# A change to a kernel

A Trainium2 kernel in raw Bass. Each change is traced through the code before it is run; then its result is given, and at the end why.

## The inputs

From the reference program:

~~~python
kernel_name = 'mk_prb_d1_jaxref_r8_7d2ec1'
~~~

The reference program's inputs, by name, type and shape:

~~~text
L0_attn_x: float32 [8, 512, 256]
L0_attn_Wq: float32 [256, 2048]
L0_attn_Wk: float32 [256, 512]
L0_attn_Wv: float32 [256, 512]
L0_attn_Wo: float32 [2048, 256]
L0_ffn_SU_ug: float32 [256]
L0_ffn_SU_dp: float32 [1024]
L0_ffn_Wscale_ug: float32 [2048]
L0_ffn_Wscale_dp: float32 [256]
L0_ffn_W_up: float32 [1024, 256]
L0_ffn_W_gate: float32 [1024, 256]
L0_ffn_W_down: float32 [256, 1024]
~~~

## The kernel

This version passes the check below. Parts that the changes do not touch are left out, as marked.

~~~python
import concourse.bass as bass
from concourse import mybir
from contextlib import ExitStack
def attention_and_ffn_block(
    nc: bass.Bass,
    x: bass.AP,
    wq: bass.AP,
    wk: bass.AP,
    wv: bass.AP,
    wo: bass.AP,
    su_in: bass.AP,
    su_mid: bass.AP,
    scale_gate_up: bass.AP,
    scale_down: bass.AP,
    w_gate_up: bass.AP,
    w_down: bass.AP,
    cos: bass.AP,
    sin: bass.AP,
    hadamard: bass.AP,
    identity: bass.AP,
    out: bass.AP,
):
# ... lines 23 to 25 left out
    ALU = mybir.AluOpType
    ACT = mybir.ActivationFunctionType
    AX = mybir.AxisListType
    P = 128
    BATCH, T, C = x.shape
    NH, NKV, D = 32, 8, 64
    HALF = D // 2
    REP = NH // NKV
    CT = C // P
    TT = T // P
    F = w_down.shape[0]
    FT = F // P
    STEPS = NKV * TT
    EPS = 1e-5
    MASKED = -3.0e38
    KV_PER_TILE = P // HALF
    SIDES = NKV // KV_PER_TILE
    ROPE_JOBS = [("k", 0), ("q", 0), ("q", 1), ("q", 2), ("q", 3), ("q", 4), ("k", 1), ("q", 5), ("q", 6), ("q", 7)]
    JOBS = len(ROPE_JOBS)
    K_STACKED = 4 * 16
    Q_STACKED = REP * 4 * 16
    def job(kind, n):
        return ROPE_JOBS.index((kind, n))
    NEXT = 1
    LAST_SLOT = STEPS + 2
    ROPE_SLOTS = {("q", 4, 0): (3, 4, 7, 8), ("k", 1, 0): (8, 9, 10, 11), ("q", 5, 0): (12, 13, 14, 15),
                  ("q", 6, 0): (16, 17, 18, 19), ("q", 7, 0): (20, 21, 22, 23), ("k", 0, NEXT): (28, 29, 30, 31)}
    NORM_SLOT = 24
    def rope_jobs(n, stage):
        return [what for what, slots in ROPE_SLOTS.items() if slots[stage] == n]
    def fillers(n):
        found = []
        if n < TT - 1:
            found.append(("v", 0, n + 1, 0))
        for part in range(2):
            found += [(kind, m, part, ahead) for kind, m, ahead in rope_jobs(n, part)]
        if n in (STEPS, STEPS + 1):
            found.append(("q", 0, n - STEPS, NEXT))
        if n >= TT + 2 and n % TT >= 2:
            found.append(("wo", n // TT - 1, n % TT - 2, 0))
        if n == NORM_SLOT + 1:
            found += [("x", 0, c, NEXT) for c in range(CT)]
        return found
    FIRST_USES = [("x", 0, 0, 0), ("x", 0, 1, 0), ("k", 0, 0, 0), ("k", 0, 1, 0), ("q", 0, 0, 0), ("q", 0, 1, 0)]
    USES = []
    HIDDEN_AFTER = {0: [0, 1], 1: [2, 3], 2: [4, 5], 3: [6, 7]}
    for n in range(4):
        for j in HIDDEN_AFTER[n]:
            if n and j == HIDDEN_AFTER[n][0]:
                USES += [("q", n, 0, 0), ("gate", j, 0, 0), ("q", n, 1, 0), ("up", j, 0, 0)]
            else:
# ... lines 77 to 81 left out
    NUSES = len(USES)
    assert NUSES % 2 == 0 and len(set(USES)) == NUSES
    def place(turn, *what):
        if turn is None:
            u = FIRST_USES.index(what)
            return u % 2, u + 1
        u = USES.index(what)
        return u % 2, len(FIRST_USES) + turn * NUSES + u + 1
    def first(row):
        return type(row) is int
    def masks_upto(n):
        return 2 * (n + 1) - (n // TT + 1)
    MASKS = masks_upto(STEPS - 1)
    def stacked(b, g, semaphores, each):
        return semaphores[g % 2], (b * (NKV // 2) + g // 2 + 1) * each
    ctx = ExitStack()
    with ctx:
        def sb(name, shape, dt=fp32):
            return ctx.enter_context(nc.sbuf_tensor(name, shape, dt))
        def sem(name):
            return ctx.enter_context(nc.semaphore(name))
# ... lines 103 to 110 left out
        ident = sb("ident", [P, P])
        later_key = sb("later_key", [P, REP, P], i8)
        masked = sb("masked", [P, 1])
        su_in_sb = sb("su_in_sb", [P, CT])
# ... lines 115 to 123 left out
        xt_p = [sb(f"xt_{s}", [P, CT, T], f32r) for s in ("hi", "lo")]
        v_sb = sb("v_sb", [P, TT, NKV * D])
        prod = sb("prod", [P, 4, T])
        with ExitStack() as prologue:
            wq_stage = prologue.enter_context(nc.sbuf_tensor("wq_stage", [P, CT, NH * D], fp32))
            gu_stage = prologue.enter_context(nc.sbuf_tensor("gu_stage", [P, CT, 2 * F], fp32))
            down_stage = prologue.enter_context(nc.sbuf_tensor("down_stage", [P, FT * C], fp32))
        qy = sb("qy", [P, 2, 2, 2, T], f32r)
        q_stack = sb("q_stack", [P, 2, REP, T], f32r)
        k_stack = sb("k_stack", [P, 2, 2, T], f32r)
        ky = sb("ky", [P, 2, 2, T], f32r)
        negmax = sb("negmax", [P, 2, REP])
        rowsum = sb("rowsum", [P, 2, REP])
        rinv = sb("rinv", [P, 2, REP])
        e_sb = sb("e_sb", [P, 2, REP, P])
        pt_sb = sb("pt_sb", [P, REP, P])
        p_cur = sb("p_cur", [P, 2, REP, P])
        p_prev = sb("p_prev", [P, 2, REP, P])
        o_t = sb("o_t", [P, REP // 2, T])
        xn = prod[:, 0:2, :].rearrange("p a (t c) -> p (a t) c", c=C)
        silu_sb = pt_sb[:, :, :].rearrange("p r q -> p (r q)")
        h_sb = [p_cur[:, n, :, :].rearrange("p r q -> p (r q)") for n in range(2)]
# ... lines 146 to 151 left out
        S = ctx.enter_context(nc.psum_tensor("S", [P, 2, 2, 2, 2 * P], fp32))
        TR = ctx.enter_context(nc.psum_tensor("TR", [P, REP, P], fp32))
        O = ctx.enter_context(nc.psum_tensor("O", [P, 512], fp32))
        PROJ = ctx.enter_context(nc.psum_tensor("PROJ", [P, 2, 512], fp32))
        S4 = S[:, :, :, :, :].rearrange("p a b h k -> p (a b) (h k)")
        def s_heads(n, which):
            return S[:, n % 2, :, :, which * P:(which + 1) * P].rearrange("p b h k -> p (b h) k")
        consts_in = sem("consts_in")
        kv_in = sem("kv_in")
        wq_in = [sem("wq_in0"), sem("wq_in1")]
        gu_in = sem("gu_in")
        wd_in = sem("wd_in")
        wo_in = sem("wo_in")
        scales_in = sem("scales_in")
# ... lines 166 to 183 left out
        xt_hi_done = sem("xt_hi_done")
        xt_done = sem("xt_done")
        proj_ready = sem("proj_ready")
        v_done = sem("v_done")
        prod_done = sem("prod_done")
        rotated = sem("rotated")
        rope_hi = sem("rope_hi")
        rope_lo = sem("rope_lo")
        q_stacked = [sem("q_stacked0"), sem("q_stacked1")]
        k_stacked = [sem("k_stacked0"), sem("k_stacked1")]
        silu_done = sem("silu_done")
        h_done = sem("h_done")
        down_done = sem("down_done")
        ffn_added = sem("ffn_added")
# ... lines 198 to 209 left out
        out_stored = sem("out_stored")
        waited = {e: sem(f"waited_{e}") for e in ("sp", "pool", "dve")}
        def wait_apart(eng, name, semaphore, value):
            eng.wait_ge(semaphore, value)
            eng.sem_inc(waited[name], 1)
        block = ctx.enter_context(nc.Block())
        CONSTS = 6
        @block.sync
        def _(sp):
            tiles = lambda w: w.rearrange("(c p) n -> p c n", p=P)
            sp.dma_start(x_in[:, :, :], x[0, :, :].rearrange("(t p) c -> p t c", p=P)).then_inc(x_loaded, 16)
            for a, w in enumerate((wk, wv)):
                sp.dma_start(kv_stage[:, a * CT * NKV * D:(a + 1) * CT * NKV * D].rearrange("p (c n) -> p c n", c=CT),
                             tiles(w)).then_inc(kv_in, 16)
            sp.wait_ge(x_loaded, 16)
            sp.dma_start(gu_stage[:, 0, :], w_gate_up[0:P, :]).then_inc(gu_in, 16)
            sp.wait_ge(kv_in, 32)
            sp.dma_start(gu_stage[:, 1, :], w_gate_up[P:2 * P, :]).then_inc(gu_in, 16)
            sp.dma_start(wd_stage[0].rearrange("p (f c) -> p f c", f=FT),
                         w_down.rearrange("(f p) c -> p f c", p=P)).then_inc(wd_in, 16)
            for n in range(2):
                sp.dma_start(scale_gu_b[n], scale_gate_up[n:n + 1, :].partition_broadcast(P)
                              ).then_inc(scales_in, 16)
            sp.dma_start(scale_d_b, scale_down.partition_broadcast(P)).then_inc(scales_in, 16)
            sp.wait_ge(gu_in, CT * 16)
            for c in range(CT):
                sp.dma_start(wq_stage[:, c, :], wq[c * P:(c + 1) * P, :]).then_inc(wq_in[c], 16)
            sp.wait_ge(wq_in[0], 16)
            sp.dma_start(wo_sb[:, :, :], wo.rearrange("(m p) c -> p m c", p=P)).then_inc(wo_in, 16)
            sp.wait_ge(fold_ready, CT * 4)
            sp.wait_ge(butterfly, 6)
            with sp.Fori(0, BATCH) as b:
                def stack_k(n):
                    side, j = divmod(n, KV_PER_TILE)
                    wait_apart(sp, "sp", rope_lo, b * JOBS + job("k", side) + 1)
                    if n >= 2:
                        wait_apart(sp, "sp", s_ready, b * STEPS + TT * (n - 1))
                    for quad in range(4):
                        sp.dma_start(k_stack[HALF * quad:HALF * (quad + 1), n % 2, :, :].bitcast(fp32),
                                     ky[HALF * j:HALF * (j + 1), quad % 2, :, :].bitcast(fp32)).then_inc(k_stacked[n % 2], 16)
                def stack_q(n):
                    wait_apart(sp, "sp", rope_lo, b * JOBS + job("q", n) + 1)
                    if n >= 2:
                        wait_apart(sp, "sp", s_ready, b * STEPS + TT * (n - 1))
                    for r in range(REP):
                        for quad in range(4):
                            sp.dma_start(q_stack[HALF * quad:HALF * (quad + 1), n % 2, r, :].bitcast(fp32),
                                         qy[HALF * r:HALF * (r + 1), n % 2, quad % 2, quad // 2, :].bitcast(fp32)
                                         ).then_inc(q_stacked[n % 2], 16)
                stack_k(0)
                stack_q(0)
                wait_apart(sp, "sp", acc_init, b + 1)
                sp.dma_start(x_in[:, :, :],
                             x[bass.ds((b + 1) % BATCH, 1), :, :].rearrange("o (t p) c -> p (o t) c", p=P)
                             ).then_inc(x_loaded, 16)
                stack_q(1)
                stack_k(1)
                for n in range(2, NKV):
                    order = (stack_q, stack_k) if n == KV_PER_TILE else (stack_k, stack_q)
                    for stack in order:
                        stack(n)
                wait_apart(sp, "sp", wo_added, (b + 1) * 2 * NKV + 2 * NKV)
                sp.dma_start(out[bass.ds(b, 1), :, :].rearrange("o (t p) c -> p (o t) c", p=P),
                             acc[:, :, :]).then_inc(out_stored, 16)
            sp.wait_ge(x_loaded, 16 * (BATCH + 1))
            sp.wait_ge(out_stored, 16 * (BATCH + 1))
        @block.gpsimd
        def _(pool):
            pool.sem_inc(out_stored, 16)
            nc.gpsimd.memset(masked[:, :], MASKED).then_inc(const_done, 1)
            nc.gpsimd.memset(later_key[:, :, :], 1).then_inc(const_done, 1)
            pool.wait_ge(const_done, 2)
            nc.gpsimd.affine_select(out=later_key[:, :, :], in_=later_key[:, :, :], compare_op=ALU.is_gt,
                                    fill=0.0, base=0, pattern=[[0, REP], [1, P]],
                                    channel_multiplier=-1).then_inc(const_done, 1)
            def rotate(row, kind, n):
                pool.wait_ge(prod_done, row * 2 * JOBS + 2 * job(kind, n) + 2)
                nc.gpsimd.tensor_tensor(prod[:, 0, :], prod[:, 0, :], prod[:, 2, :], ALU.subtract
                                        ).then_inc(rotated, 1)
                nc.gpsimd.tensor_tensor(prod[:, 3, :], prod[:, 3, :], prod[:, 1, :], ALU.add
                                        ).then_inc(rotated, 1)
            rotate(0, "k", 0)
            pool.wait_ge(wd_in, 16)
            pool.wait_ge(w_lo, 1)
            for level in range(3):
                src, dst = wd_stage[level % 2], wd_stage[(level + 1) % 2]
                h = 1 << level
                v_src = src.rearrange("p (a two h c) -> p a two (h c)", two=2, h=h, c=C)
                v_dst = dst.rearrange("p (a two h c) -> p a two (h c)", two=2, h=h, c=C)
                if level:
                    pool.wait_ge(butterfly, 2 * level)
                nc.gpsimd.tensor_tensor(v_dst[:, :, 0, :], v_src[:, :, 0, :], v_src[:, :, 1, :], ALU.add
                                        ).then_inc(butterfly, 1)
                nc.gpsimd.tensor_tensor(v_dst[:, :, 1, :], v_src[:, :, 0, :], v_src[:, :, 1, :], ALU.subtract
                                        ).then_inc(butterfly, 1)
            with pool.Fori(0, BATCH) as b:
                def mask(n):
                    if n >= 2:
                        pool.wait_ge(pv_done, b * STEPS + n - 1)
                    wait_apart(pool, "pool", t_copied, b * STEPS + n + 1)
                    nc.gpsimd.affine_select(out=p_cur[:, n % 2, :, :], in_=pt_sb[:, :, :], compare_op=ALU.is_ge,
                                            fill=0.0, base=0, pattern=[[0, REP], [1, P]],
                                            channel_multiplier=-1).then_inc(p_masked, 1)
                    if n % TT:
                        nc.gpsimd.affine_select(out=p_prev[:, n % 2, :, :], in_=pt_sb[:, :, :],
                                                compare_op=ALU.is_gt, fill=0.0, base=0,
                                                pattern=[[0, REP], [-1, P]],
                                                channel_multiplier=1).then_inc(p_masked, 1)
                rotate(b, "q", 0)
                pool.wait_ge(x_loaded, b * 16 + 16)
                wait_apart(pool, "pool", out_stored, b * 16 + 16)
                nc.gpsimd.tensor_copy(acc[:, :, :], x_in[:, :, :]).then_inc(acc_init, 1)
                for n in range(1, 4):
                    rotate(b, "q", n)
                for n in range(STEPS + 2):
                    if n >= 2:
                        mask(n - 2)
                    for kind, m, ahead in rope_jobs(n, 1):
                        rotate(b + ahead, kind, m)
        @block.scalar
        def _(act):
            act.dma_start(ident[:, :], identity).then_inc(consts_in, 16)
            act.dma_start(had, hadamard.rearrange("s p n -> p s n")).then_inc(consts_in, 16)
            act.dma_start(su_in_sb[:, :], su_in).then_inc(consts_in, 16)
            act.dma_start(su_mid_sb[:, :], su_mid).then_inc(consts_in, 16)
            act.dma_start(cos_sb[:, :], cos).then_inc(consts_in, 16)
            act.dma_start(sin_sb[:, :], sin).then_inc(consts_in, 16)
            def deviation(row):
                act.wait_ge(var_done, row + 1)
                nc.scalar.activation(std[:, :], var_eps[:, :], ACT.Sqrt).then_inc(std_done, 1)
            def load_table(function):
                nc.scalar.activation(spare[:, :], ident[:, 0:1], function)
            def x_high(turn, ahead, c):
                bank, filled = place(turn, "x", 0, c, ahead)
                act.wait_ge(proj_ready, filled)
                nc.scalar.activation(xt_p[0][:, c, :], PROJ[:, bank, :], ACT.Copy).then_inc(xt_hi_done, 1)
            def high(row, kind, n):
                if kind == "q" and n >= 2:
                    act.wait_ge(*stacked(row, n - 2, q_stacked, Q_STACKED))
                if kind == "k" and (n or not first(row)):
                    prior, last = (row, KV_PER_TILE) if n else (row - 1, NKV)
                    for m in (2, 1):
                        act.wait_ge(*stacked(prior, last - m, k_stacked, K_STACKED))
                act.wait_ge(rotated, row * 2 * JOBS + 2 * job(kind, n) + 2)
                y = qy[:, n % 2, :, 0, :] if kind == "q" else ky[:, :, 0, :]
                nc.scalar.activation(y, prod[:, 0:4:3, :], ACT.Copy).then_inc(rope_hi, 1)
            deviation(0)
            act.wait_ge(kv_in, 32)
            nc.scalar.activation(wk_p[0][:, :, :].rearrange("p c n -> p (c n)"), kv_stage[:, 0:CT * NKV * D], ACT.Copy)
            nc.scalar.activation(wv_p[0][:, :, :].rearrange("p c n -> p (c n)"), kv_stage[:, CT * NKV * D:], ACT.Copy
                                 ).then_inc(w_hi, 1)
            x_high(None, 0, 0)
            x_high(None, 0, 1)
            for n in range(CT * 4):
                c, k = divmod(n, 4)
                act.wait_ge(fold_scaled, n + 1)
                nc.scalar.activation(wgu_p[0][:, c, k * 512:(k + 1) * 512], folded[:, n % 2, :], ACT.Copy
                                     ).then_inc(fold_hi, 1)
            for c in range(CT):
                act.wait_ge(wq_in[c], 16)
                nc.scalar.activation(wq_p[0][:, c, :], wq_stage[:, c, :], ACT.Copy, scale=D ** -0.5).then_inc(w_hi, 1)
            high(0, "k", 0)
            with act.Fori(0, BATCH) as b:
                def v_copy(i):
                    bank, filled = place(b, "v", 0, i, 0)
                    act.wait_ge(proj_ready, filled)
                    nc.scalar.activation(v_sb[:, i, :], PROJ[:, bank, :], ACT.Copy).then_inc(v_done, 1)
                def silu(j):
                    bank, filled = place(b, "gate", j, 0, 0)
                    act.wait_ge(proj_ready, filled)
                    if j >= 1:
                        act.wait_ge(h_done, b * FT + j)
                    nc.scalar.activation(silu_sb, PROJ[:, bank, :], ACT.Silu).then_inc(silu_done, 1)
                def exps(n):
                    act.wait_ge(max_done, b * STEPS + n + 1)
                    for r in range(REP):
                        last = nc.scalar.activation(e_sb[:, n % 2, r, :], s_heads(n, 1)[:, r, :], ACT.Exp,
                                                    bias=negmax[:, n % 2, r:r + 1],
                                                    accum_out=rowsum[:, n % 2, r:r + 1])
                    last.then_inc(exp_done, 1)
                def t_copy(n):
                    act.wait_ge(t_ready, b * STEPS + n + 1)
                    if n >= 1:
                        act.wait_ge(p_masked, b * MASKS + masks_upto(n - 1))
                    nc.scalar.activation(pt_sb[:, :, :], TR[:, :, :], ACT.Copy).then_inc(t_copied, 1)
                def o_copy(n):
                    i = n % TT
                    act.wait_ge(pv_done, b * STEPS + n + 1)
                    nc.scalar.activation(o_t[:, :, i * P:(i + 1) * P],
                                         O[:, 0:2 * P].rearrange("p (m q) -> p m q", m=2), ACT.Copy
                                         ).then_inc(o_copied, 1)
                silu(0)
                high(b, "q", 0)
                silu(1)
                for n in range(1, 4):
                    hidden = HIDDEN_AFTER[n]
                    if n == 3:
                        deviation(b + 1)
                    silu(hidden[0])
                    high(b, "q", n)
                    for j in hidden[1:]:
                        silu(j)
                load_table(ACT.Exp)
                v_copy(0)
                for n in range(LAST_SLOT + 1):
                    for kind, m, part, ahead in fillers(n):
                        if kind == "v":
                            v_copy(part)
                        elif kind == "x" and part == 0:
                            x_high(b, ahead, part)
                    if 2 <= n <= STEPS + 1:
                        t_copy(n - 2)
                    if n < STEPS:
                        exps(n)
                    if n == STEPS - 1:
                        load_table(ACT.Silu)
                    for kind, m, part, ahead in fillers(n):
                        if kind == "x" and part == 1:
                            x_high(b, ahead, part)
                    if n >= 3:
                        o_copy(n - 3)
                    for kind, m, ahead in rope_jobs(n, 2):
                        high(b + ahead, kind, m)
        @block.vector
        def _(dve):
            def low(dst, full, high):
                return nc.vector.tensor_tensor(dst, full, high.bitcast(fp32), ALU.subtract)
            def low_scaled(dst, full, high):
                return nc.vector.scalar_tensor_tensor(out=dst, in0=full, scalar=D ** -0.5, in1=high.bitcast(fp32),
                                                      op0=ALU.mult, op1=ALU.subtract)
            dve.sem_inc(wo_added, 2 * NKV)
            dve.wait_ge(consts_in, CONSTS * 16)
            def row_stats(row):
                dve.wait_ge(x_loaded, row * 16 + 16)
                for t in range(TT):
                    last = nc.vector.bn_stats(stats[:, t, :], x_in[:, t, :])
                last.then_inc(stats_done, 1)
                wait_apart(dve, "dve", stats_done, row + 1)
                for t in range(TT):
                    last = nc.vector.bn_aggr(moments[:, t, :], stats[:, t, :])
                last.then_inc(moments_done, 1)
                dve.wait_ge(moments_done, row + 1)
                nc.vector.tensor_scalar(var_eps[:, :], moments[:, :, 1], EPS, None, ALU.add).then_inc(var_done, 1)
            def row_rstd(row):
                dve.wait_ge(std_done, row + 1)
                nc.vector.reciprocal(rstd[:, :], std[:, :]).then_inc(rstd_done, 1)
            def row_normalised(row):
                dve.wait_ge(rstd_done, row + 1)
                for t in range(TT):
                    nc.vector.tensor_scalar(xn[:, t, :], x_in[:, t, :], moments[:, t, 0:1], rstd[:, t:t + 1],
                                            ALU.subtract, ALU.mult).then_inc(xn_done, 1)
            def x_low(turn, row, ahead, c):
                bank, _ = place(turn, "x", 0, c, ahead)
                dve.wait_ge(xt_hi_done, row * CT + c + 1)
                low(xt_p[1][:, c, :], PROJ[:, bank, :], xt_p[0][:, c, :]).then_inc(xt_done, 1)
            def products(turn, row, ahead, kind, n, part):
                j = job(kind, n)
                bank, filled = place(turn, kind, n, part, ahead)
                if part == 0 and (j or not first(row)):
                    dve.wait_ge(rope_lo, row * JOBS + j)
                dve.wait_ge(proj_ready, filled)
                nc.vector.tensor_tensor(prod[:, 3 * part, :], PROJ[:, bank, :], cos_sb[:, :], ALU.mult)
                nc.vector.tensor_tensor(prod[:, 1 + part, :], PROJ[:, bank, :], sin_sb[:, :], ALU.mult
                                        ).then_inc(prod_done, 1)
            def low_half(row, kind, n):
                y = qy[:, n % 2, :, :, :] if kind == "q" else ky[:, :, :, :]
                dve.wait_ge(rope_hi, row * JOBS + job(kind, n) + 1)
                low(y[:, :, 1, :], prod[:, 0:4:3, :], y[:, :, 0, :]).then_inc(rope_lo, 1)
            row_stats(0)
            row_rstd(0)
            row_normalised(0)
            dve.wait_ge(w_hi, 1)
            low(wk_p[1][:, :, :].rearrange("p c n -> p (c n)"), kv_stage[:, 0:CT * NKV * D],
                wk_p[0][:, :, :].rearrange("p c n -> p (c n)"))
            low(wv_p[1][:, :, :].rearrange("p c n -> p (c n)"), kv_stage[:, CT * NKV * D:],
                wv_p[0][:, :, :].rearrange("p c n -> p (c n)")).then_inc(w_lo, 1)
            for c in range(CT):
# ... lines 487 to 493 left out
            def fold_weights(n):
                c, k = divmod(n, 4)
                dve.wait_ge(fold_ready, n + 1)
                if n >= 2:
                    dve.wait_ge(fold_lo, n - 1)
                nc.vector.scalar_tensor_tensor(
                    out=folded[:, n % 2, :], in0=S4[:, n % 4, :], scalar=su_in_sb[:, c:c + 1],
                    in1=scale_gu_b[k // 2][:, (k % 2) * 512:(k % 2 + 1) * 512],
                    op0=ALU.mult, op1=ALU.mult).then_inc(fold_scaled, 1)
            fold_weights(0)
            for n in range(CT * 4):
# ... lines 505 to 507 left out
                dve.wait_ge(fold_hi, n + 1)
                low(wgu_p[1][:, c, k * 512:(k + 1) * 512], folded[:, n % 2, :],
                    wgu_p[0][:, c, k * 512:(k + 1) * 512]).then_inc(fold_lo, 1)
            for c in range(CT):
                dve.wait_ge(w_hi, c + 2)
                low_scaled(wq_p[1][:, c, :], wq_stage[:, c, :], wq_p[0][:, c, :]).then_inc(w_lo, 1)
            low_half(0, "k", 0)
            products(None, 0, 0, "q", 0, 0)
            products(None, 0, 0, "q", 0, 1)
            for n in range(FT // 2):
                dve.wait_ge(fold_ready, CT * 4 + n + 1)
                for k in range(2):
                    last = nc.vector.scalar_tensor_tensor(
# ... lines 521 to 523 left out
            with dve.Fori(0, BATCH) as b:
                def hidden(j):
                    bank, filled = place(b, "up", j, 0, 0)
                    dve.wait_ge(silu_done, b * FT + j + 1)
                    dve.wait_ge(proj_ready, filled)
                    nc.vector.tensor_tensor(h_sb[j % 2], PROJ[:, bank, :], silu_sb, ALU.mult).then_inc(h_done, 1)
                def wo_add(g, part):
                    bank, filled = place(b, "wo", g, part, 0)
                    k = 2 * g + part
                    dve.wait_ge(proj_ready, filled)
                    if k >= 2:
                        dve.wait_ge(wo_added, (b + 1) * 2 * NKV + k - 1)
                    a = acc[:, 2 * part:2 * part + 2, :]
                    nc.vector.tensor_tensor(a, PROJ[:, bank, :].rearrange("p (t c) -> p t c", t=2), a, ALU.add
                                            ).then_inc(wo_added, 1)
                def fold(n):
                    wait_apart(dve, "dve", s_ready, b * STEPS + n + 1)
                    own = s_heads(n, 1)
                    earlier = s_heads(n, 0) if n % TT else masked[:, :].rearrange("p (a k) -> p a k", a=1).to_broadcast([P, REP, P])
                    nc.vector.copy_predicated(own, later_key[:, :, :], earlier).then_inc(s_folded, 1)
                    dve.wait_ge(s_folded, b * STEPS + n + 1)
                    nc.vector.tensor_reduce(negmax[:, n % 2, :], own, axis=AX.X, op=ALU.max, negate=True
                                            ).then_inc(max_done, 1)
                def normalise(n):
                    dve.wait_ge(exp_done, b * STEPS + n + 1)
                    nc.vector.reciprocal(rinv[:, n % 2, :], rowsum[:, n % 2, :]).then_inc(rinv_done, 1)
                    dve.wait_ge(rinv_done, b * STEPS + n + 1)
                    e = e_sb[:, n % 2, :, :]
                    r = rinv[:, n % 2, :].rearrange("p (r o) -> p r o", o=1).to_broadcast([P, REP, P])
                    nc.vector.tensor_tensor(e, e, r, ALU.mult).then_inc(norm_done, 1)
                hidden(0)
                low_half(b, "q", 0)
                hidden(1)
                for n in range(1, 4):
                    products(b, b, 0, "q", n, 0)
                    products(b, b, 0, "q", n, 1)
                    js = HIDDEN_AFTER[n]
                    hidden(js[0])
                    if n == 2:
                        row_stats(b + 1)
                    low_half(b, "q", n)
                    for j in js[1:]:
                        hidden(j)
                dve.wait_ge(down_done, b + 1)
                dve.wait_ge(acc_init, b + 1)
                nc.vector.tensor_tensor(acc[:, :, :], S4[:, :, 0:C], acc[:, :, :], ALU.add).then_inc(ffn_added, 1)
                dve.wait_ge(ffn_added, b + 1)
                for n in range(LAST_SLOT + 1):
                    if n < STEPS:
                        fold(n)
                    if 1 <= n <= STEPS:
                        normalise(n - 1)
                    if n == 1:
                        row_rstd(b + 1)
                    for kind, m, ahead in rope_jobs(n, 3):
                        low_half(b + ahead, kind, m)
                    if n == NORM_SLOT:
                        dve.wait_ge(rope_lo, b * JOBS + JOBS)
                        row_normalised(b + 1)
                    for kind, m, part, ahead in fillers(n):
                        if kind == "wo":
                            wo_add(m, part)
                        elif kind == "x":
                            x_low(b, b + ahead, ahead, part)
                        elif kind != "v":
                            products(b, b + ahead, ahead, kind, m, part)
                wo_add(NKV - 1, 1)
        @block.tensor
        def _(pe):
            def three(dst, lhs, rhs, first=True, last=True):
                nc.tensor.matmul(dst, lhs[0], rhs[0], start=first, stop=False)
                nc.tensor.matmul(dst, lhs[0], rhs[1], start=False, stop=False)
                return nc.tensor.matmul(dst, lhs[1], rhs[0], start=False, stop=last)
            pe.wait_ge(consts_in, CONSTS * 16)
            def has_read(b, u):
                what, n, part, ahead = USES[u]
                turn = b - 1 if u < 0 else b
                row = turn + ahead
                if what == "wo":
                    return wo_added, (turn + 1) * 2 * NKV + 2 * n + part + 1
# ... lines 604 to 612 left out
            def bank(turn, *what):
                if turn is None:
                    u = FIRST_USES.index(what)
                    if u >= 4:
                        pe.wait_ge(prod_done, u - 3)
                    elif u >= 2:
                        pe.wait_ge(xt_done, u - 1)
                else:
                    u = USES.index(what)
                    pe.wait_ge(*has_read(turn, u - 2))
                return PROJ[:, u % 2, :]
            def transposed_x(turn, row, ahead, c):
                dst = bank(turn, "x", 0, c, ahead)
                for t in range(TT):
                    pe.wait_ge(xn_done, row * TT + t + 1)
                    last = nc.tensor.transpose(dst[:, t * P:(t + 1) * P], xn[:, t, c * P:(c + 1) * P], ident[:, :])
                last.then_inc(proj_ready, 1)
            def project(turn, row, ahead, kind, n, part):
                w = wq_p if kind == "q" else wk_p
                col = (2 * n + part) * P
                dst = bank(turn, kind, n, part, ahead)
                pe.wait_ge(xt_done, row * CT + CT)
                for c in range(CT):
                    last = three(dst, [a[:, c, col:col + P] for a in w], [a[:, c, :] for a in xt_p],
                                 c == 0, c == CT - 1)
                last.then_inc(proj_ready, 1)
            for c in range(CT):
                transposed_x(None, 0, 0, c)
            def first_heads(kind, parts_split):
                pe.wait_ge(w_lo, parts_split)
                for part in range(2):
                    project(None, 0, 0, kind, 0, part)
# ... lines 645 to 656 left out
            for n in range(FT // 2):
                pe.wait_ge(fold_scaled, CT * 4 - 3 + n)
                nc.tensor.matmul(S4[:, n, :], had[:, 0, :], wd_stage[1][:, n * 512:(n + 1) * 512],
                                 start=True, stop=True).then_inc(fold_ready, 1)
            pe.wait_ge(fold_lo, CT * 4)
            pe.wait_ge(wd_done, FT // 2)
            pe.wait_ge(wo_in, 16)
            with pe.Fori(0, BATCH) as b:
                def values(i):
                    dst = bank(b, "v", 0, i, 0)
                    for c in range(CT):
                        last = three(dst, [a[:, c, i * P:(i + 1) * P] for a in xt_p], [a[:, c, :] for a in wv_p],
                                     c == 0, c == CT - 1)
                    last.then_inc(proj_ready, 1)
                def hidden(name, j):
                    col = (2 * j + (name == "up")) * P
                    dst = bank(b, name, j, 0, 0)
                    for c in range(CT):
                        last = three(dst, [a[:, c, col:col + P] for a in wgu_p], [a[:, c, :] for a in xt_p],
                                     c == 0, c == CT - 1)
                    last.then_inc(proj_ready, 1)
                def down(j):
                    pe.wait_ge(h_done, b * FT + j + 1)
                    for t in range(TT):
                        last = nc.tensor.matmul(S4[:, t, 0:C], h_sb[j % 2][:, t * P:(t + 1) * P], wd_sb[:, j, :],
                                                start=j == 0, stop=j == FT - 1)
                    if j == FT - 1:
                        last.then_inc(down_done, 1)
                def scores(n):
                    g, i = divmod(n, TT)
                    if i == 0:
                        pe.wait_ge(*stacked(b, g, q_stacked, Q_STACKED))
                        pe.wait_ge(*stacked(b, g, k_stacked, K_STACKED))
                    if n >= 2:
                        pe.wait_ge(exp_done, b * STEPS + n - 1)
                    k0, k1 = max(i - 1, 0) * P, (i + 1) * P
                    for r in range(REP):
                        dst = S[:, n % 2, r // 2, r % 2, 2 * P - (k1 - k0):2 * P]
                        q = q_stack[:, g % 2, r, i * P:(i + 1) * P]
                        nc.tensor.matmul(dst, q, k_stack[:, g % 2, 0, k0:k1], start=True, stop=False)
                        last = nc.tensor.matmul(dst, q, k_stack[:, g % 2, 1, k0:k1], start=False, stop=True)
                    last.then_inc(s_ready, 1)
                def transposes(n):
                    pe.wait_ge(norm_done, b * STEPS + n + 1)
                    if n >= 1:
                        pe.wait_ge(t_copied, b * STEPS + n)
                    for r in range(REP):
                        last = nc.tensor.transpose(TR[:, r, :], e_sb[:, n % 2, r, :], ident[:, :])
                    last.then_inc(t_ready, 1)
                def values_mixed(n):
                    g, i = divmod(n, TT)
                    pe.wait_ge(p_masked, b * MASKS + masks_upto(n) - (1 if i else 0))
                    if n < TT:
                        pe.wait_ge(v_done, b * TT + n + 1)
                    if n >= 1:
                        pe.wait_ge(o_copied, b * STEPS + n)
                    for earlier in range(2 if i else 1):
                        if earlier:
                            pe.wait_ge(p_masked, b * MASKS + masks_upto(n))
                        p = (p_cur, p_prev)[earlier]
                        for odd in range(2):
                            last = nc.tensor.matmul(O[odd * D:(odd + 1) * D, 0:2 * P].rearrange("p (m q) -> p m q", m=2),
                                                    v_sb[:, i - earlier, g * D:(g + 1) * D], p[:, n % 2, odd:REP:2, :],
                                                    start=earlier == 0, stop=i == 0 or earlier == 1)
                    last.then_inc(pv_done, 1)
                def project_out(g, part):
                    dst = bank(b, "wo", g, part, 0)
                    pe.wait_ge(o_copied, b * STEPS + TT * g + 2 * part + 2)
                    for t in range(2):
                        for m in range(2):
                            tok = (2 * part + t) * P
                            last = nc.tensor.matmul(dst[:, t * C:(t + 1) * C], o_t[:, m, tok:tok + P],
                                                    wo_sb[:, 2 * g + m, :], start=m == 0, stop=m == 1)
                    last.then_inc(proj_ready, 1)
# ... lines 731 to 759 left out
def kernel(**inputs):
# ... lines 761 to 764 left out
    NH, NKV, D, T = 32, 8, 64, 512
    C = a["L0_attn_x"].shape[2]
    F = a["L0_ffn_W_down"].shape[1]
    H, REP, FT = D // 2, NH // NKV, F // 128
# ... lines 769 to 777 left out
    cos = np.tile(np.cos(angle).astype(f4).T, (4, 1))
    sin = np.tile(np.sin(angle).astype(f4).T, (4, 1))
# ... lines 780 to 791 left out
    for name, v in named.items():
        v = np.ascontiguousarray(v)
        arrays[name] = v
        args.append(nc.dram_tensor(name, v.shape, mybir.dt.from_np(v.dtype), kind="ExternalInput").ap())
    shape = a["L0_attn_x"].shape
    args.append(nc.dram_tensor("out", shape, mybir.dt.float32, kind="ExternalOutput").ap())
# ... lines 798 to 801 left out
~~~

## The check

Each version is built for the chip and then run in the instruction-level simulator with its race detector on. The run must end, and the outputs must be finite and agree with the reference within bounds. A version can fail by a data race, a semaphore race, a deadlock, NaN or inf, wrong values, a read of memory that it has not written, or a refusal by the build. The simulator fills memory that was never written with NaN and refuses most reads of bytes that still belong to an earlier tile. The race detector takes semaphore waits and drains, with what follows from them, as order. Queue order serves between TensorE's matmuls and transposes, except in the row-tile case below; on another engine it does not order a compute instruction's write after an earlier compute instruction's read, whatever the distance. It also counts as data races, when nothing orders them, two engines on one PSUM bank and 32-partition quadrant, reads included; two matmuls from different row tiles of one tiling mode into one bank and quadrant; and two Pool instructions in which different Q7 cores both read or both write the same 16 partitions, the cores being counted from each operand's start partition. A wait on an engine's compute instruction covers its earlier compute instructions. Most reads of SBUF or PSUM bytes last written under another tensor's name are refused, padding included.

## Change 1, to the kernel above

~~~diff
--- before.py
+++ after.py
@@ -43,13 +43,13 @@
     ROPE_JOBS = [("k", 0), ("q", 0), ("q", 1), ("q", 2), ("q", 3), ("q", 4), ("k", 1), ("q", 5), ("q", 6), ("q", 7)]
     JOBS = len(ROPE_JOBS)
     K_STACKED = 4 * 16
-    Q_STACKED = REP * 4 * 16
+    Q_STACKED = REP * 2 * 16
     def job(kind, n):
         return ROPE_JOBS.index((kind, n))
     NEXT = 1
     LAST_SLOT = STEPS + 2
-    ROPE_SLOTS = {("q", 4, 0): (3, 4, 7, 8), ("k", 1, 0): (8, 9, 10, 11), ("q", 5, 0): (12, 13, 14, 15),
-                  ("q", 6, 0): (16, 17, 18, 19), ("q", 7, 0): (20, 21, 22, 23), ("k", 0, NEXT): (28, 29, 30, 31)}
+    ROPE_SLOTS = {("q", 4, 0): (3, 4), ("k", 1, 0): (8, 9), ("q", 5, 0): (12, 13),
+                  ("q", 6, 0): (16, 17), ("q", 7, 0): (20, 21), ("k", 0, NEXT): (28, 29)}
     NORM_SLOT = 24
     def rope_jobs(n, stage):
         return [what for what, slots in ROPE_SLOTS.items() if slots[stage] == n]
@@ -128,10 +128,10 @@
             wq_stage = prologue.enter_context(nc.sbuf_tensor("wq_stage", [P, CT, NH * D], fp32))
             gu_stage = prologue.enter_context(nc.sbuf_tensor("gu_stage", [P, CT, 2 * F], fp32))
             down_stage = prologue.enter_context(nc.sbuf_tensor("down_stage", [P, FT * C], fp32))
-        qy = sb("qy", [P, 2, 2, 2, T], f32r)
-        q_stack = sb("q_stack", [P, 2, REP, T], f32r)
-        k_stack = sb("k_stack", [P, 2, 2, T], f32r)
-        ky = sb("ky", [P, 2, 2, T], f32r)
+        qy = sb("qy", [P, 2, 2, T])
+        q_stack = sb("q_stack", [P, 2, REP // 2, T])
+        k_stack = sb("k_stack", [P, 2, T])
+        ky = sb("ky", [P, 2, T])
         negmax = sb("negmax", [P, 2, REP])
         rowsum = sb("rowsum", [P, 2, REP])
         rinv = sb("rinv", [P, 2, REP])
@@ -187,8 +187,6 @@
         v_done = sem("v_done")
         prod_done = sem("prod_done")
         rotated = sem("rotated")
-        rope_hi = sem("rope_hi")
-        rope_lo = sem("rope_lo")
         q_stacked = [sem("q_stacked0"), sem("q_stacked1")]
         k_stacked = [sem("k_stacked0"), sem("k_stacked1")]
         silu_done = sem("silu_done")
@@ -241,20 +239,21 @@
             with sp.Fori(0, BATCH) as b:
                 def stack_k(n):
                     side, j = divmod(n, KV_PER_TILE)
-                    wait_apart(sp, "sp", rope_lo, b * JOBS + job("k", side) + 1)
+                    wait_apart(sp, "sp", rotated, (b * JOBS + job("k", side) + 1) * 2)
                     if n >= 2:
                         wait_apart(sp, "sp", s_ready, b * STEPS + TT * (n - 1))
                     for quad in range(4):
-                        sp.dma_start(k_stack[HALF * quad:HALF * (quad + 1), n % 2, :, :].bitcast(fp32),
-                                     ky[HALF * j:HALF * (j + 1), quad % 2, :, :].bitcast(fp32)).then_inc(k_stacked[n % 2], 16)
+                        sp.dma_start(k_stack[HALF * quad:HALF * (quad + 1), n % 2, :],
+                                     ky[HALF * j:HALF * (j + 1), quad % 2, :]).then_inc(k_stacked[n % 2], 16)
                 def stack_q(n):
-                    wait_apart(sp, "sp", rope_lo, b * JOBS + job("q", n) + 1)
+                    wait_apart(sp, "sp", rotated, (b * JOBS + job("q", n) + 1) * 2)
                     if n >= 2:
                         wait_apart(sp, "sp", s_ready, b * STEPS + TT * (n - 1))
                     for r in range(REP):
-                        for quad in range(4):
-                            sp.dma_start(q_stack[HALF * quad:HALF * (quad + 1), n % 2, r, :].bitcast(fp32),
-                                         qy[HALF * r:HALF * (r + 1), n % 2, quad % 2, quad // 2, :].bitcast(fp32)
+                        for part in range(2):
+                            at = D * (r // 2) + HALF * part
+                            sp.dma_start(q_stack[at:at + HALF, n % 2, r % 2, :],
+                                         qy[HALF * r:HALF * (r + 1), n % 2, part, :]
                                          ).then_inc(q_stacked[n % 2], 16)
                 stack_k(0)
                 stack_q(0)
@@ -283,10 +282,17 @@
                                     fill=0.0, base=0, pattern=[[0, REP], [1, P]],
                                     channel_multiplier=-1).then_inc(const_done, 1)
             def rotate(row, kind, n):
+                if kind == "q" and n >= 2:
+                    pool.wait_ge(*stacked(row, n - 2, q_stacked, Q_STACKED))
+                if kind == "k" and (n or not first(row)):
+                    prior, last = (row, KV_PER_TILE) if n else (row - 1, NKV)
+                    for m in (2, 1):
+                        pool.wait_ge(*stacked(prior, last - m, k_stacked, K_STACKED))
                 pool.wait_ge(prod_done, row * 2 * JOBS + 2 * job(kind, n) + 2)
-                nc.gpsimd.tensor_tensor(prod[:, 0, :], prod[:, 0, :], prod[:, 2, :], ALU.subtract
+                y = qy[:, n % 2, :, :] if kind == "q" else ky[:, :, :]
+                nc.gpsimd.tensor_tensor(y[:, 0, :], prod[:, 0, :], prod[:, 2, :], ALU.subtract
                                         ).then_inc(rotated, 1)
-                nc.gpsimd.tensor_tensor(prod[:, 3, :], prod[:, 3, :], prod[:, 1, :], ALU.add
+                nc.gpsimd.tensor_tensor(y[:, 1, :], prod[:, 3, :], prod[:, 1, :], ALU.add
                                         ).then_inc(rotated, 1)
             rotate(0, "k", 0)
             pool.wait_ge(wd_in, 16)
@@ -343,16 +349,6 @@
                 bank, filled = place(turn, "x", 0, c, ahead)
                 act.wait_ge(proj_ready, filled)
                 nc.scalar.activation(xt_p[0][:, c, :], PROJ[:, bank, :], ACT.Copy).then_inc(xt_hi_done, 1)
-            def high(row, kind, n):
-                if kind == "q" and n >= 2:
-                    act.wait_ge(*stacked(row, n - 2, q_stacked, Q_STACKED))
-                if kind == "k" and (n or not first(row)):
-                    prior, last = (row, KV_PER_TILE) if n else (row - 1, NKV)
-                    for m in (2, 1):
-                        act.wait_ge(*stacked(prior, last - m, k_stacked, K_STACKED))
-                act.wait_ge(rotated, row * 2 * JOBS + 2 * job(kind, n) + 2)
-                y = qy[:, n % 2, :, 0, :] if kind == "q" else ky[:, :, 0, :]
-                nc.scalar.activation(y, prod[:, 0:4:3, :], ACT.Copy).then_inc(rope_hi, 1)
             deviation(0)
             act.wait_ge(kv_in, 32)
             nc.scalar.activation(wk_p[0][:, :, :].rearrange("p c n -> p (c n)"), kv_stage[:, 0:CT * NKV * D], ACT.Copy)
@@ -368,7 +364,6 @@
             for c in range(CT):
                 act.wait_ge(wq_in[c], 16)
                 nc.scalar.activation(wq_p[0][:, c, :], wq_stage[:, c, :], ACT.Copy, scale=D ** -0.5).then_inc(w_hi, 1)
-            high(0, "k", 0)
             with act.Fori(0, BATCH) as b:
                 def v_copy(i):
                     bank, filled = place(b, "v", 0, i, 0)
@@ -399,15 +394,12 @@
                                          O[:, 0:2 * P].rearrange("p (m q) -> p m q", m=2), ACT.Copy
                                          ).then_inc(o_copied, 1)
                 silu(0)
-                high(b, "q", 0)
                 silu(1)
                 for n in range(1, 4):
                     hidden = HIDDEN_AFTER[n]
                     if n == 3:
                         deviation(b + 1)
-                    silu(hidden[0])
-                    high(b, "q", n)
-                    for j in hidden[1:]:
+                    for j in hidden:
                         silu(j)
                 load_table(ACT.Exp)
                 v_copy(0)
@@ -428,8 +420,6 @@
                             x_high(b, ahead, part)
                     if n >= 3:
                         o_copy(n - 3)
-                    for kind, m, ahead in rope_jobs(n, 2):
-                        high(b + ahead, kind, m)
         @block.vector
         def _(dve):
             def low(dst, full, high):
@@ -466,15 +456,11 @@
                 j = job(kind, n)
                 bank, filled = place(turn, kind, n, part, ahead)
                 if part == 0 and (j or not first(row)):
-                    dve.wait_ge(rope_lo, row * JOBS + j)
+                    dve.wait_ge(rotated, (row * JOBS + j) * 2)
                 dve.wait_ge(proj_ready, filled)
                 nc.vector.tensor_tensor(prod[:, 3 * part, :], PROJ[:, bank, :], cos_sb[:, :], ALU.mult)
                 nc.vector.tensor_tensor(prod[:, 1 + part, :], PROJ[:, bank, :], sin_sb[:, :], ALU.mult
                                         ).then_inc(prod_done, 1)
-            def low_half(row, kind, n):
-                y = qy[:, n % 2, :, :, :] if kind == "q" else ky[:, :, :, :]
-                dve.wait_ge(rope_hi, row * JOBS + job(kind, n) + 1)
-                low(y[:, :, 1, :], prod[:, 0:4:3, :], y[:, :, 0, :]).then_inc(rope_lo, 1)
             row_stats(0)
             row_rstd(0)
             row_normalised(0)
@@ -511,7 +497,6 @@
             for c in range(CT):
                 dve.wait_ge(w_hi, c + 2)
                 low_scaled(wq_p[1][:, c, :], wq_stage[:, c, :], wq_p[0][:, c, :]).then_inc(w_lo, 1)
-            low_half(0, "k", 0)
             products(None, 0, 0, "q", 0, 0)
             products(None, 0, 0, "q", 0, 1)
             for n in range(FT // 2):
@@ -552,7 +537,6 @@
                     r = rinv[:, n % 2, :].rearrange("p (r o) -> p r o", o=1).to_broadcast([P, REP, P])
                     nc.vector.tensor_tensor(e, e, r, ALU.mult).then_inc(norm_done, 1)
                 hidden(0)
-                low_half(b, "q", 0)
                 hidden(1)
                 for n in range(1, 4):
                     products(b, b, 0, "q", n, 0)
@@ -561,7 +545,6 @@
                     hidden(js[0])
                     if n == 2:
                         row_stats(b + 1)
-                    low_half(b, "q", n)
                     for j in js[1:]:
                         hidden(j)
                 dve.wait_ge(down_done, b + 1)
@@ -575,10 +558,8 @@
                         normalise(n - 1)
                     if n == 1:
                         row_rstd(b + 1)
-                    for kind, m, ahead in rope_jobs(n, 3):
-                        low_half(b + ahead, kind, m)
                     if n == NORM_SLOT:
-                        dve.wait_ge(rope_lo, b * JOBS + JOBS)
+                        dve.wait_ge(rotated, (b * JOBS + JOBS) * 2)
                         row_normalised(b + 1)
                     for kind, m, part, ahead in fillers(n):
                         if kind == "wo":
@@ -690,11 +671,12 @@
                     if n >= 2:
                         pe.wait_ge(exp_done, b * STEPS + n - 1)
                     k0, k1 = max(i - 1, 0) * P, (i + 1) * P
-                    for r in range(REP):
-                        dst = S[:, n % 2, r // 2, r % 2, 2 * P - (k1 - k0):2 * P]
-                        q = q_stack[:, g % 2, r, i * P:(i + 1) * P]
-                        nc.tensor.matmul(dst, q, k_stack[:, g % 2, 0, k0:k1], start=True, stop=False)
-                        last = nc.tensor.matmul(dst, q, k_stack[:, g % 2, 1, k0:k1], start=False, stop=True)
+                    for slot in range(2):
+                        for half in range(2):
+                            dst = S[:, n % 2, half, slot, 2 * P - (k1 - k0):2 * P]
+                            rows = slice(half * D, (half + 1) * D)
+                            last = nc.tensor.matmul(dst, q_stack[rows, g % 2, slot, i * P:(i + 1) * P],
+                                                    k_stack[rows, g % 2, k0:k1], start=True, stop=True)
                     last.then_inc(s_ready, 1)
                 def transposes(n):
                     pe.wait_ge(norm_done, b * STEPS + n + 1)
~~~

### Trace

1. The hunks in order:
 - `Q_STACKED` becomes 128; `ROPE_SLOTS` keeps two stages.
 - `qy`, `q_stack`, `k_stack` and `ky` become plain fp32 and half as large.
 - `rope_hi` and `rope_lo` disappear.
 - `stack_k` and `stack_q` wait on `rotated`; a `q_stack` half now holds one head.
 - Pool's `rotate` takes over the `stacked` waits and writes `qy` or `ky` directly.
 - ACT loses `high`; DVE loses `low_half`.
 - `products` and the `NORM_SLOT` wait use `rotated`.
 - `scores` uses K = 64 matmuls on partitions 0-63 and 64-127.

2. Counts. `stack_q` issues 4 heads × 2 parts = 8 DMAs, 128 increments, equal to `REP * 2 * 16`. `stack_k` still issues 4, which is 64. `rotated` gains 2 per job: job 0 of row 0 ends at 2, q0 at 4, and the last job of row b at `(b*10+10)*2`. Only Pool increments it. The counts agree.

3. Does the mathematics hold? `k_stack` quads 0,1 hold the two rope parts at partitions 0-63, and quads 2,3 a copy at 64-127. Head r sits at `D * (r // 2)`, slot `r % 2`. In `scores`, half h and slot s take head 2h+s into `S[:, n % 2, h, s]`, and `s_heads` flattens `(b h)` to the same 2h+s. Start partitions are 0 and 64 for both operands, so they match. The contraction is over 32+32 rows, and fp32 replaces the split. Head order is right.

4. Row tiles and PSUM. One `[n%2, half]` slice is 2 × 256 × 4 = 2048 bytes, one bank. Half 0 goes to one bank and half 1 to another, so the two row tiles never share a bank. The Trainium skill says different row tiles may not access one bank at the same time; here each bank stays with one row tile from n to n+2. `start=True` twice in one bank clears only bits, and neither group accumulates afterwards. No conflict.

5. Can Pool's new waits deadlock? q2 waits for `stack_q(0)`, which needs `rotated` 4 in row 0; Pool already gave that. q3 waits for `stack_q(1)`, behind `acc_init`, also issued earlier by Pool. q4 at slot 4 waits for `stack_q(2)`, which needs `s_ready` 4, that is scores(3); mask(2) comes before it on Pool. k1 at slot 9 waits for k stacks 2 and 3, the latter needing `s_ready` 8. k0 of the next row at slot 29 waits for stacks 6 and 7, needing `s_ready` 24. PE's full slot order is partly left out, but the printed dependencies show no cycle.

6. Is `prod` reused safely? `products` waits for `(row*10+j)*2`, so both Pool reads of the previous job are finished. `xn` overlays `prod[:, 0:2]`, and its `NORM_SLOT` wait covers all ten jobs. For row b+1, q0 overwrites `qy[0]` after `prod_done` from DVE, which has followed `s_ready` of scores that waited for `q_stacked`. This holds.

7. Do the smaller tensors change addresses? `wq_stage`, `gu_stage` and `down_stage` are opened in `with ExitStack() as prologue:`, which closes before `qy` is allocated, so the later tensors reuse their bytes. C = 256 (CT = 2), F = 1024: `wq_stage` is 2 × 2048 × 4 = 16 KiB, `gu_stage` 16 KiB, `down_stage` 8 KiB. From the common base they are at 0-16, 16-32 and 32-40 KiB.
 Before: `qy` 0-16, `q_stack` 16-32, `k_stack` 32-40, `ky` 40-48. `ky` lay past every stage.
 After: `qy` 0-8, `q_stack` 8-16, `k_stack` 16-20, `ky` 20-24. `ky` now lies on `gu_stage[:, 0, 1024:2048]`.

8. Who uses those bytes, and when? SP loads them early: `sp.dma_start(gu_stage[:, 0, :], w_gate_up[0:P, :])`, after `x_loaded` only. PE's weight fold consumes `gu_stage`; its matmuls are left out, but `fold_ready` is what DVE's `fold_weights` waits for over eight chunks (c, k), and the chunks with k = 2, 3 are columns 1024-2047.
 Pool's `rotate(0, "k", 0)` stands in the prologue, before the butterfly. It skips the `stacked` waits, since row 0 is an int and n = 0. Its one wait is `prod_done` at 2, and it then writes `ky[:, 0, :]` and `ky[:, 1, :]`, 2 KiB each, over chunks 2 and 3.

9. Does something order this write after the fold? `prod_done` 2 comes from DVE's k products, which depend on PE's k projection, `w_lo` and `xt_done`. Printed DVE code requires q0's products after the fold loop, and q0 part 0 waits for `rotated` 2; the k products belong to lines 487-493, ahead of `fold_weights(0)`, as the FIRST_USES order and `first_heads` suggest. Those lines are left out, so their exact place is inferred. Pool has no wait for `gu_in`, `fold_ready` or `fold_lo` before `rotate(0, "k", 0)`. SP's `fold_ready` wait protects only the stacking DMAs. In the old version the same call wrote `prod` alone, and `ky` was written by ACT after its whole fold loop, at an address outside the stages.

10. So Pool's write to `ky` is unordered with PE's reads of `gu_stage`, and possibly with the load itself. If Pool wins, PE's read of bytes last written under `ky` is an unordered read after write; if PE wins, an unordered write after read remains.

11. Other moved overlays. `qy` over `wq_stage`: rotate(q0) waits for q0 products, which follow DVE's `low_scaled`, itself after `w_hi`. `k_stack` over `gu_stage`: SP waits for `fold_ready` 8 and `butterfly` 6. `silu_sb` is now near 28-30 KiB; ACT writes it after its waits on `fold_scaled`, after every fold. These close.

12. Forecast: the arithmetic, counts and PSUM placement hold, but shrinking the tensors slides `ky` under `gu_stage` while its first write moves into the prologue with no wait for the fold. A data race between Pool and PE over those 4 KiB ranks first. The inferred placement of the left-out k products and fold matmuls is the remaining doubt.

Verdict before the run: it fails with a data race (chance of passing: 7 in 100).

### Result

The version failed with a data race.

~~~text
RaceCondition: Single-core race (core 0)
WRITE(p_cur) without proper synchronization with prior op WRITE(gu_stage) that updates gu_in to 32, but this WRITE only waited on gu_in >= 0. Both are SDMA packets (numbered per (queue, engine) ring, over the whole run, in the order their producers registered them): prior is packets on HWDGE queue of SP (qSPDynamicHW) engines 0,1,2,3,4,5,6,7,8,9,10,11,12,13,14,15 (#4 on engine 0); current is packets on HWDGE queue of SP (qSPDynamicHW) engines 0,1,2,3,4,5,6,7,8,9,10,11,12,13,14,15 (#6 on engine 0): same ring (engine 0), but no packet from #4 up to (not including) #6 carries DMB or WB, and a bit [cut]
Prior Instruction I-58 :  SP DMACopy wait:S[kv_in]>=32 out=[dt.float32@gu_stage_set+2048:[[4096, 128], [1, 2048]]] in=[dt.float32@w_gate_up_set+262144:[[2048, 128], [1, 2048]]] queue=qSPDynamicHW mode=Copy oob_is_err=True cce_op=AluOpType.bypass single_packet=False ant_dge_precooked=True  update:S[gu_in]+=16
Current Instruction I-60 :  SP DMACopy out=[dt.float32@p_cur_set:[[1024, 128], [1, 1024]]] in=[dt.float32@scale_gate_up_set:[[0, 128], [1, 1024]]] queue=qSPDynamicHW mode=Copy oob_is_err=True cce_op=AluOpType.bypass single_packet=False ant_dge_precooked=True  update:S[scales_in]+=16
~~~

## Trying a fix

The message says that I-60, SP's load of `scale_gu_b[0]` into `p_cur`, writes bytes of `gu_stage[:, 1, :]` without a wait for I-58, the load that raises `gu_in` to 32; its text is cut. The three stages fill 40 KiB, and later tensors reuse those bytes. Before the change, `qy`, `q_stack`, `k_stack` filled exactly 16 + 16 + 8 KiB, so `ky` and `p_cur` lay beyond. The halved shapes fill 8 + 8 + 4, so `ky` lies at 20 KiB and `p_cur` near 30, inside `gu_stage` (16 to 32). A repair can put back the missing 20 KiB before `ky`. A longer `gu_in` wait would leave the live stage data overwritten, and `ky`, `e_sb`, `pt_sb`, `p_prev` and `o_t` have slid too; one spacer after `k_stack` cures all.

~~~diff
--- before.py
+++ after.py
@@ -132,4 +132,5 @@
         q_stack = sb("q_stack", [P, 2, REP // 2, T])
         k_stack = sb("k_stack", [P, 2, T])
+        stage_rest = sb("stage_rest", [P, CT * (NH * D + 2 * F) + FT * C - 10 * T])
         ky = sb("ky", [P, 2, T])
         negmax = sb("negmax", [P, 2, REP])
~~~

The spacer is 10240 - 5120 = 5120 floats, 20 KiB, so `ky` and everything after it start at 40 KiB, past all stages. `qy` and `q_stack` now cover only `wq_stage`, guarded through `prod_done` 4 and `rotated` 4; `k_stack` covers `gu_stage`, guarded by `fold_ready` 8. The total stays below the original's. Remaining risk: an order that `high` and `low_half` gave in passing, or a slot order in left-out PE lines that clashes with Pool's new waits. Neither shows in the printed code, so a pass is likely. Chance of passing: 86 in 100.

The patched version passed the check.

The pass confirms that the 20 KiB spacer `stage_rest` is enough; the patched version was not run on a chip. It cures the fault, since the loads now reach separate bytes and no wait is added. It gives up 20 KiB of the room that the change freed. Allocating `ky` and the later tensors ahead of the stages is another place to mend. That `fold_ready` 8 guards `k_stack` rests on left-out fold matmuls.

## Why change 1 failed

The rule that decides the case is in the message: the second write waited only for `gu_in >= 0`, and sharing a ring does not order a write after an earlier write. Before the change only the addresses kept the two loads apart, since `sp.wait_ge(gu_in, CT * 16)` comes after both.

A chip would be harmed: the Trainium skill's DMA page says that when a later descriptor on one engine and queue completes, an earlier one is sure to have finished reading but not writing. Even ordered, one write would destroy data the fold needs: the overlap covers columns 1560 to 2047 of the second half (not run).

The trace in hindsight. Step 7 decided it: the smaller tensors slide under the stages, with sizes that the message's 4096-element row confirms. The pair named was another.

Step 12 says "A data race between Pool and PE over those 4 KiB ranks first"; the true pair is two SP DMAs, on `gu_stage[:, 1, :]` and `p_cur`. Step 11's list of overlays omits `p_cur`, though step 7's sums lead on to 30 KiB + 96 bytes for it.

Steps 9 and 10 rest on left-out lines for the k products and fold matmuls; no run shows the `ky` race. The patched version does not have it, as `ky` starts at 40 KiB there. That version's pass also settles the counts, row tiles and Pool waits for the simulator.

To carry over. When a change shrinks tensors allocated over a closed scope's staging buffers, recompute the offset of every later tensor, and check any that now falls inside them for every access, under its own name or through an alias, that can happen while the buffers are still being loaded or read.
